# Routing slot tables packed four experts to the partition axis, plus PE warm-up matmuls, later attention-weight loads and retuned filler budgets

A Trainium2 kernel in Tile, reviewed for correctness before it was run.

## The reference

~~~python
import numpy as np
import jax
import jax.numpy as jnp
def _softmax(x, axis=-1):
    return jax.nn.softmax(x, axis=axis)
def _gelu(x):
    return jax.nn.gelu(x, approximate=True)
def _silu(x):
    return jax.nn.silu(x)
def _sigmoid(x):
    return jax.nn.sigmoid(x)
def _layernorm(x, axis=-1, eps=1e-05):
    m = jnp.mean(x, axis=axis, keepdims=True)
    v = jnp.var(x, axis=axis, keepdims=True)
    return (x - m) / jnp.sqrt(v + eps)
def _scatter_add(tgt, idx, src, axis=0):
    return tgt.at[idx].add(src)
def _segment_sum(src, seg, n):
    return jax.ops.segment_sum(src, seg, n)
kernel_name = 'mk_macaron_d1_jaxref_r8_9a9d88'
def setup_inputs(seed: int=0):
    np.random.seed(seed)
    _w = jnp.asarray
    def _L0_attn_setup():
        import jax, jax.numpy as jnp
        import numpy as np
        B, T, C = (2, 256, 256)
        NH, NKV, HD = (16, 8, 32)
        SOFTCAP = 50.0
        ROPE_BASE = 10000.0
        def _rotate_half(x):
            x1, x2 = (x[..., :x.shape[-1] // 2], x[..., x.shape[-1] // 2:])
            return jnp.concatenate((-x2, x1), axis=-1)
        def _rope_cos_sin(t, head_dim, dtype):
            inv_freq = 1.0 / ROPE_BASE ** (jnp.arange(0, head_dim, 2, dtype=jnp.int32).astype(jnp.float32) / head_dim)
            pos = jnp.arange(t, dtype=jnp.float32)
            freqs = pos[:, None] * inv_freq[None, :]
            emb = jnp.concatenate((freqs, freqs), axis=-1)
            return (jnp.cos(emb).astype(dtype)[None, None], jnp.sin(emb).astype(dtype)[None, None])
        key = jax.random.key(seed)
        ks = jax.random.split(key, 5)
        s = 0.02
        return {'X': jax.random.normal(ks[0], (B, T, C), dtype=jnp.float32), 'Wq': jax.random.normal(ks[1], (C, NH * HD), dtype=jnp.float32) * s, 'Wk': jax.random.normal(ks[2], (C, NKV * HD), dtype=jnp.float32) * s, 'Wv': jax.random.normal(ks[3], (C, NKV * HD), dtype=jnp.float32) * s, 'Wo': jax.random.normal(ks[4], (NH * HD, C), dtype=jnp.float32) * s}
    _L0_attn_in = _L0_attn_setup()
    def _L0_ffn_setup():
        import jax, jax.numpy as jnp
        import numpy as np
        B, S, H = (2, 256, 256)
        E, K, F = (32, 4, 176)
        FS = 704
        EPS = 1e-06
        CAP = 128
        key = jax.random.key(seed)
        ks = jax.random.split(key, 10)
        s = 0.02
        return {'hidden_states': jax.random.normal(ks[0], (B, S, H), jnp.float32), 'w_norm': 1.0 + 0.02 * jax.random.normal(ks[1], (H,), jnp.float32), 'w_router': s * jax.random.normal(ks[2], (H, E), jnp.float32), 'w_gate': s * jax.random.normal(ks[3], (E, H, F), jnp.float32), 'w_up': s * jax.random.normal(ks[4], (E, H, F), jnp.float32), 'w_down': s * jax.random.normal(ks[5], (E, F, H), jnp.float32), 'sw_gate': s * jax.random.normal(ks[6], (H, FS), jnp.float32), 'sw_up': s * jax.random.normal(ks[7], (H, FS), jnp.float32), 'sw_down': s * jax.random.normal(ks[8], (FS, H), jnp.float32), 'w_shared_gate': s * jax.random.normal(ks[9], (H, 1), jnp.float32)}
    _L0_ffn_in = _L0_ffn_setup()
    _d = {'L0_attn_X': _L0_attn_in['X'], 'L0_attn_Wq': _L0_attn_in['Wq'], 'L0_attn_Wk': _L0_attn_in['Wk'], 'L0_attn_Wv': _L0_attn_in['Wv'], 'L0_attn_Wo': _L0_attn_in['Wo'], 'L0_ffn_w_norm': _L0_ffn_in['w_norm'], 'L0_ffn_w_router': _L0_ffn_in['w_router'], 'L0_ffn_w_gate': _L0_ffn_in['w_gate'], 'L0_ffn_w_up': _L0_ffn_in['w_up'], 'L0_ffn_w_down': _L0_ffn_in['w_down'], 'L0_ffn_sw_gate': _L0_ffn_in['sw_gate'], 'L0_ffn_sw_up': _L0_ffn_in['sw_up'], 'L0_ffn_sw_down': _L0_ffn_in['sw_down'], 'L0_ffn_w_shared_gate': _L0_ffn_in['w_shared_gate']}
    _x0 = _d['L0_attn_X']
    _d['L0_attn_X'] = jax.random.normal(jax.random.fold_in(jax.random.key(seed), 1), (16, 256, 256), dtype=_x0.dtype)
    del _x0
    return _d
def reference(L0_attn_X, L0_attn_Wq, L0_attn_Wk, L0_attn_Wv, L0_attn_Wo, L0_ffn_w_norm, L0_ffn_w_router, L0_ffn_w_gate, L0_ffn_w_up, L0_ffn_w_down, L0_ffn_sw_gate, L0_ffn_sw_up, L0_ffn_sw_down, L0_ffn_w_shared_gate):
    def _L0_attn_ref(X, Wq, Wk, Wv, Wo):
        import jax, jax.numpy as jnp
        import numpy as np
        B, T, C = (2, 256, 256)
        NH, NKV, HD = (16, 8, 32)
        SOFTCAP = 50.0
        ROPE_BASE = 10000.0
        def _rotate_half(x):
            x1, x2 = (x[..., :x.shape[-1] // 2], x[..., x.shape[-1] // 2:])
            return jnp.concatenate((-x2, x1), axis=-1)
        def _rope_cos_sin(t, head_dim, dtype):
            inv_freq = 1.0 / ROPE_BASE ** (jnp.arange(0, head_dim, 2, dtype=jnp.int32).astype(jnp.float32) / head_dim)
            pos = jnp.arange(t, dtype=jnp.float32)
            freqs = pos[:, None] * inv_freq[None, :]
            emb = jnp.concatenate((freqs, freqs), axis=-1)
            return (jnp.cos(emb).astype(dtype)[None, None], jnp.sin(emb).astype(dtype)[None, None])
        b, t, c = X.shape
        n_rep = NH // NKV
        q = (X @ Wq).reshape(b, t, NH, HD).transpose(0, 2, 1, 3)
        k = (X @ Wk).reshape(b, t, NKV, HD).transpose(0, 2, 1, 3)
        v = (X @ Wv).reshape(b, t, NKV, HD).transpose(0, 2, 1, 3)
        cos, sin = _rope_cos_sin(t, HD, X.dtype)
        q = q * cos + _rotate_half(q) * sin
        k = k * cos + _rotate_half(k) * sin
        k = jnp.repeat(k, n_rep, axis=1)
        v = jnp.repeat(v, n_rep, axis=1)
        scale = 256.0 ** (-0.5)
        att = jnp.einsum('bhqd,bhkd->bhqk', q, k) * scale
        att = SOFTCAP * jnp.tanh(att / SOFTCAP)
        causal = jnp.tril(jnp.ones((t, t), dtype=bool))
        att = jnp.where(causal[None, None], att, -jnp.inf)
        att = jax.nn.softmax(att, axis=-1)
        y = jnp.einsum('bhqk,bhkd->bhqd', att, v)
        y = y.transpose(0, 2, 1, 3).reshape(b, t, NH * HD)
        return y @ Wo
    def _L0_ffn_ref(hidden_states, w_norm, w_router, w_gate, w_up, w_down, sw_gate, sw_up, sw_down, w_shared_gate):
        import jax, jax.numpy as jnp
        import numpy as np
        B, S, H = (2, 256, 256)
        E, K, F = (32, 4, 176)
        FS = 704
        EPS = 1e-06
        CAP = 128
        inp = hidden_states
        xf = inp.astype(jnp.float32)
        var = jnp.mean(xf * xf, axis=-1, keepdims=True)
        x = (w_norm * (xf * jax.lax.rsqrt(var + EPS))).astype(inp.dtype)
        Bq, Sq, Hq = x.shape
        x = x.reshape(-1, Hq)
        T = Bq * Sq
        logits = x @ w_router
        probs = jax.nn.softmax(logits.astype(jnp.float32), axis=-1)
        w_topk, sel = jax.lax.top_k(probs, K)
        w_topk = w_topk.astype(x.dtype)
        flat_e = sel.reshape(-1)
        order = jnp.argsort(flat_e)
        sorted_e = flat_e[order]
        counts = jnp.zeros((E,), jnp.int32).at[flat_e].add(1)
        starts = jnp.cumsum(counts) - counts
        pos = jnp.arange(T * K) - starts[sorted_e]
        tok = order // K
        valid = pos < CAP
        dest = jnp.where(valid, pos, CAP)
        buf = jnp.zeros((E, CAP + 1, Hq), x.dtype).at[sorted_e, dest].set(x[tok])
        buf = buf[:, :CAP]
        g = jnp.einsum('ech,ehf->ecf', buf, w_gate)
        u = jnp.einsum('ech,ehf->ecf', buf, w_up)
        y = jnp.einsum('ecf,efh->ech', jax.nn.silu(g) * u, w_down)
        wv = w_topk.reshape(-1)[order] * valid.astype(x.dtype)
        gath = y[sorted_e, jnp.minimum(pos, CAP - 1)]
        out = jnp.zeros((T, Hq), x.dtype).at[tok].add(gath * wv[:, None])
        sh = jax.nn.silu(x @ sw_gate) * (x @ sw_up) @ sw_down
        sh = jax.nn.sigmoid(x @ w_shared_gate) * sh
        out = out + sh
        return inp + out.reshape(Bq, Sq, Hq)
    x = L0_attn_X
    x = x + 0.5 * _L0_ffn_ref(_layernorm(x, axis=-1), L0_ffn_w_norm, L0_ffn_w_router, L0_ffn_w_gate, L0_ffn_w_up, L0_ffn_w_down, L0_ffn_sw_gate, L0_ffn_sw_up, L0_ffn_sw_down, L0_ffn_w_shared_gate)
    x = x + _L0_attn_ref(_layernorm(x, axis=-1), L0_attn_Wq, L0_attn_Wk, L0_attn_Wv, L0_attn_Wo)
    x = x + 0.5 * _L0_ffn_ref(_layernorm(x, axis=-1), L0_ffn_w_norm, L0_ffn_w_router, L0_ffn_w_gate, L0_ffn_w_up, L0_ffn_w_down, L0_ffn_sw_gate, L0_ffn_sw_up, L0_ffn_sw_down, L0_ffn_w_shared_gate)
    return x
_drawn_inputs = setup_inputs
def setup_inputs(seed=0):
    import zlib
    import numpy as np
    out = dict(_drawn_inputs(seed))
    spreads = {}
    factors = {'L0_attn_Wq': 8.0,
     'L0_attn_Wk': 8.0,
     'L0_attn_Wv': 3.769,
     'L0_attn_Wo': 3.772,
     'L0_ffn_w_norm': 8.0,
     'L0_ffn_w_router': 8.0,
     'L0_ffn_w_gate': 8.0,
     'L0_ffn_w_up': 8.0,
     'L0_ffn_w_down': 8.0,
     'L0_ffn_sw_gate': 6.956,
     'L0_ffn_sw_up': 6.87,
     'L0_ffn_sw_down': 6.856,
     'L0_ffn_w_shared_gate': 8.0}
    for name, (base, spread) in spreads.items():
        noise = np.random.default_rng([zlib.crc32(name.encode()), seed]).standard_normal(out[name].shape)
        drawn = base * np.exp(spread * noise) if base else spread * noise
        out[name] = jnp.asarray(drawn.astype(out[name].dtype))
    for name, factor in factors.items():
        out[name] = (out[name] * factor).astype(out[name].dtype)
    return out
~~~

## The kernel before

This version passed the check below.

~~~python
from contextlib import ExitStack
import numpy as np
import concourse.bass as bass
import concourse.tile as tile
from concourse import mybir
from concourse._compat import with_exitstack
F32 = mybir.dt.float32
BF16 = mybir.dt.bfloat16
I32 = mybir.dt.int32
AF = mybir.ActivationFunctionType
ALU = mybir.AluOpType
AX = mybir.AxisListType
PSUM = bass.MemoryType.PSUM
DRAM = bass.MemoryType.DRAM
P = 128
NB, T, C = 16, 256, 256
NTOK = NB * T
NT = NTOK // P
GT = 4
NG = NT // GT
GW = GT * P
NH, NKV, HD = 16, 8, 32
E, TOPK, F = 32, 4, 176
FR = 64
FE = F - FR
FS = 704
FC = [(0, 128), (128, 128), (256, 128), (384, 128), (512, 128), (640, FR)]
CAP = 128
LN_EPS = 1e-5
RMS_EPS = 1e-6
SOFTCAP = 50.0
QK_SCALE = 256.0 ** -0.5
TINY = float(np.finfo(np.float32).tiny)
XW = C + E
ET = mybir.EngineType
ROUTE_FILL, SLOT_FILL, FIRST_FILL, EXPERT_FILL, SUM_FILL, PROJECT_FILL = 3.0, 2.5, 6.0, 2.4, 17.0, 1.5
LAST_FILL = 8.0
SPARE = (1.0, 0.0, 3.0, 4.0)
PROJECT_PIECES = ((2, 1), (0, 2), (2, 1), (0, 0))
_COLS = {}
_n = 0
for _name, _w in [("ident", P), ("cos", T), ("sin", T), ("triu", P), ("iota", CAP),
                  ("ustrict", NT), ("last", P), ("slot", 1), ("spare", 1), ("base", 1)]:
    _COLS[_name] = (_n, _w)
    _n += _w
NCONST = _n
def _constants():
    k = np.zeros((P, NCONST), np.float32)
    def put(name, value):
        o, w = _COLS[name]
        k[: value.shape[0], o : o + w] = value
    put("ident", np.eye(P))
    inv = (1.0 / np.float32(10000.0) ** (np.arange(0, HD, 2).astype(np.float32) / np.float32(HD))).astype(np.float32)
    freqs = np.arange(T, dtype=np.float32)[:, None] * inv[None, :]
    emb = np.concatenate([freqs, freqs], -1)
    put("cos", np.tile(np.cos(emb).T, (P // HD, 1)))
    sign = np.where(np.arange(HD) < HD // 2, -1.0, 1.0)
    put("sin", np.tile(np.sin(emb).T * sign[:, None], (P // HD, 1)))
    put("triu", np.triu(np.ones((P, P))))
    put("iota", np.tile(np.arange(CAP) + 0.5, (P, 1)))
    put("ustrict", np.triu(np.ones((NT, NT)), 1))
    last = np.zeros((NT, P))
    last[NT - 1] = 1.0
    put("last", last)
    p = np.arange(P)[:, None]
    put("slot", p + 0.5)
    put("spare", p + NTOK - P)
    put("base", p * P)
    return k
@with_exitstack
def macaron_kernel(ctx: ExitStack, tc: tile.TileContext, X, Wq, Wk, Wv, Wo, w_norm, w_router, w_gate, w_up,
                   w_down, sw_gate, sw_up, sw_down, w_shared_gate, consts, out):
    nc = tc.nc
    xf = X.rearrange("b t c -> (b t) c")
    of = out.rearrange("b t c -> (b t) c")
    ctx.enter_context(tc.manual_schedule(engines={ET.PE}))
    cpool = ctx.enter_context(tc.tile_pool(name="consts", bufs=1))
    dram = ctx.enter_context(tc.tile_pool(name="dram", bufs=1, space=DRAM))
    stat = ctx.enter_context(tc.tile_pool(name="stat", bufs=3))
    rows = ctx.enter_context(tc.tile_pool(name="rows", bufs=2))
    big = ctx.enter_context(tc.tile_pool(name="big", bufs=2, space=PSUM))
    ps1 = ctx.enter_context(tc.tile_pool(name="ps1", bufs=2, space=PSUM))
    kc = cpool.tile([P, NCONST], F32, name="kc")
    x = cpool.tile([P, NT, C], F32, name="x")
    def load_x(g):
        nc.sync.dma_start(
            x[:, g * GT : (g + 1) * GT, :], xf[g * GW : (g + 1) * GW, :].rearrange("(t p) c -> p t c", p=P)
        )
    load_x(0)
    nc.sync.dma_start(kc[:, 0:P], consts[:, 0:P])
    def const(name, parts=P):
        o, w = _COLS[name]
        return kc[:parts, o : o + w]
    ident = const("ident")
    cosb = const("cos").unsqueeze(1).to_broadcast([P, 2, T])
    sinb = const("sin").unsqueeze(1).to_broadcast([P, 2, T])
    slot = const("slot")
    zero = cpool.tile([P, XW], F32, name="zero")
    nc.gpsimd.memset(zero, 0.0)
    power = cpool.tile([P, GT], F32, name="power")
    nc.gpsimd.memset(power, -0.5)
    wnorm = cpool.tile([P, 2], F32, name="wnorm")
    nc.sync.dma_start(wnorm, w_norm.rearrange("(c p) -> p c", p=P))
    wr = cpool.tile([P, 2, E + 1], F32, name="wr")
    nc.sync.dma_start(wr[:, :, 0:E], w_router.rearrange("(c p) e -> p c e", p=P))
    nc.sync.dma_start(wr[:, :, E : E + 1], w_shared_gate.rearrange("(c p) e -> p c e", p=P))
    sw = cpool.tile([P, 2, 2 * FS], F32, name="sw")
    swv = [w.rearrange("(c p) f -> p c f", p=P) for w in (sw_gate, sw_up)]
    f0 = FC[-1][0]
    for s in range(2):
        nc.sync.dma_start(sw[:, :, s * f0 : (s + 1) * f0], swv[s][:, :, 0:f0])
        nc.sync.dma_start(sw[:, :, 2 * f0 + s * FR : 2 * f0 + (s + 1) * FR], swv[s][:, :, f0:FS])
    load_x(1)
    swd = cpool.tile([P, len(FC), C], F32, name="swd")
    nc.sync.dma_start(swd[:, 0:5, :], sw_down[0:640, :].rearrange("(c p) d -> p c d", p=P))
    nc.sync.dma_start(swd[0:64, 5, :], sw_down[640:FS, :])
    for g in range(2, NG):
        load_x(g)
    nc.sync.dma_start(kc[:, P:], consts[:, P:])
    triu = cpool.tile([P, P], BF16, name="triu")
    nc.vector.tensor_copy(triu, const("triu"))
    wq = cpool.tile([P, 2, 2, 2, P], F32, name="wq")
    for c in range(2):
        for m in range(2):
            for s in range(2):
                nc.sync.dma_start(
                    wq[:, c, m, s].rearrange("p (i d) -> p i d", d=HD),
                    Wq[c * P : (c + 1) * P, m * 256 : (m + 1) * 256]
                    .rearrange("p (i s d) -> p s i d", s=2, d=HD)[:, s],
                )
    wk = cpool.tile([P, 2, C], F32, name="wk")
    nc.sync.dma_start(wk, Wk.rearrange("(c p) d -> p c d", p=P))
    wv = cpool.tile([P, 2, C], F32, name="wv")
    nc.sync.dma_start(wv, Wv.rearrange("(c p) d -> p c d", p=P))
    wo = cpool.tile([P, 2, 2, C], F32, name="wo")
    for m in range(2):
        for i in range(4):
            nc.sync.dma_start(
                wo[HD * i : HD * (i + 1), m],
                Wo.rearrange("(m i s d) c -> m i d s c", m=2, i=4, s=2)[m, i],
            )
    ones = cpool.tile([P, HD], F32, name="ones")
    nc.gpsimd.memset(ones, 1.0)
    xnT = cpool.tile([P, 2, NTOK], F32, name="xnT")
    mask = cpool.tile([P, E, NT], BF16, name="mask")
    gate = cpool.tile([P, NT], F32, name="gate")
    xtab, acc = [], []
    for n in range(2):
        xt_ = dram.tile([NTOK + CAP, XW], F32, name=f"xtab{n}")
        nc.sync.dma_start(xt_[NTOK:, :], zero)
        xtab.append(xt_)
        acc.append(dram.tile([NTOK + CAP, C], F32, name=f"acc{n}"))
    def clear(n):
        r = (NTOK + CAP) // P
        tc.keep_in_program_order(
            nc.sync.dma_start(
                acc[n].rearrange("(p r) d -> p r d", r=r), zero[:, 0:C].unsqueeze(1).to_broadcast([P, r, C])
            )
        )
    def moments(g):
        mv = stat.tile([P, GT, 2], F32, name="mv", bufs=5)
        for t in range(GT):
            st = stat.tile([P, 6], F32, name="st")
            nc.vector.bn_stats(st, x[:, g * GT + t, :])
            nc.vector.bn_aggr(mv[:, t, :], st)
        s1 = stat.tile([P, GT], F32, name="s1", bufs=5)
        nc.gpsimd.tensor_scalar_add(s1, mv[:, :, 1], LN_EPS)
        nc.gpsimd.tensor_tensor(s1, s1, power, ALU.pow)
        return mv, s1
    def route(n, g):
        mv, s1 = moments(g)
        s2 = stat.tile([P, GT], F32, name="s2", bufs=5)
        nc.gpsimd.tensor_mul(s2, s1, s1)
        nc.gpsimd.tensor_mul(s2, s2, mv[:, :, 1])
        nc.gpsimd.tensor_scalar_add(s2, s2, RMS_EPS)
        nc.gpsimd.tensor_tensor(s2, s2, power, ALU.pow)
        nc.gpsimd.tensor_mul(s2, s2, s1)
        xa = stat.tile([P, GT], F32, name="xa", bufs=5)
        nc.gpsimd.tensor_scalar(xa, s1, 0.5, 1.0, ALU.mult, ALU.add)
        xb = stat.tile([P, GT], F32, name="xb", bufs=5)
        nc.gpsimd.tensor_mul(xb, s1, mv[:, :, 0])
        nc.gpsimd.tensor_scalar_mul(xb, xb, -0.5)
        yield 0.0
        xr = rows.tile([P, GT, XW], F32, name="xr")
        for t in range(GT):
            i = g * GT + t
            nc.vector.tensor_scalar(
                xr[:, t, 0:C], x[:, i, :], mv[:, t, 0:1], s2[:, t : t + 1], ALU.subtract, ALU.mult
            )
        yield 0.0
        for h in range(GT // 2):
            pt = ps1.tile([P, 2, 2, P], F32, tag="mm", name="pt")
            for j in range(2):
                t = 2 * h + j
                for c in range(2):
                    nc.tensor.transpose(pt[:, c, j, :], xr[:, t, c * P : (c + 1) * P], ident)
            i0 = (g * GT + 2 * h) * P
            for c in range(2):
                nc.scalar.activation(
                    xnT[:, c, i0 : i0 + 2 * P], pt[:, c].rearrange("p j t -> p (j t)"), AF.Identity,
                    scale=wnorm[:, c : c + 1],
                )
            yield 0.5
            if h == 0:
                for t in range(GT):
                    i = g * GT + t
                    nc.scalar.activation(
                        x[:, i, :], x[:, i, :], AF.Identity, bias=xb[:, t : t + 1], scale=xa[:, t : t + 1]
                    )
                yield 0.0
        pl = ps1.tile([P, GT, E + 1], F32, tag="mm", name="pl")
        for t in range(GT):
            i = g * GT + t
            for c in range(2):
                nc.tensor.matmul(
                    pl[:, t, :], lhsT=xnT[:, c, i * P : (i + 1) * P], rhs=wr[:, c, :], start=(c == 0), stop=(c == 1)
                )
        lg = stat.tile([P, GT, E + 1], F32, name="lg", bufs=2)
        nc.vector.tensor_copy(lg, pl)
        nc.vector.tensor_copy(gate[:, g * GT : (g + 1) * GT], lg[:, :, E])
        mx = stat.tile([P, GT, 1], F32, name="mx")
        nc.vector.tensor_reduce(mx[:, :, 0], lg[:, :, 0:E], AX.X, ALU.max)
        ex = stat.tile([P, GT, E], F32, name="ex", bufs=2)
        nc.vector.tensor_sub(ex, lg[:, :, 0:E], mx.to_broadcast([P, GT, E]))
        yield 1.9
        nc.scalar.activation(ex, ex, AF.Exp)
        yield 0.0
        tot = stat.tile([P, GT, 1], F32, name="tot")
        nc.vector.tensor_reduce(tot[:, :, 0], ex, AX.X, ALU.add)
        nc.vector.reciprocal(tot, tot)
        pr = stat.tile([P, GT, E + 4], F32, name="pr", bufs=2)
        nc.vector.memset(pr[:, :, E : E + 4], -1.0)
        nc.vector.tensor_mul(ex, ex, tot.to_broadcast([P, GT, E]))
        nc.vector.scalar_tensor_tensor(pr[:, :, 0:E], ex, TINY, ex, ALU.is_ge, ALU.mult)
        nc.gpsimd.tensor_copy(xr[:, :, C:XW], pr[:, :, 0:E])
        nc.sync.dma_start(xtab[n][g * GW : (g + 1) * GW, :].rearrange("(t p) c -> p t c", p=P), xr)
        top = stat.tile([P, GT, 8], F32, name="top")
        hit = stat.tile([P, GT, E + 4], F32, name="hit", bufs=2)
        for t in range(GT):
            nc.vector.max(top[:, t, :], pr[:, t, 0:E])
        nc.vector.memset(top[:, :, TOPK:8], -1.0)
        for t in range(GT):
            nc.vector.match_replace(hit[:, t, :], top[:, t, :], pr[:, t, :], 2.0)
        nc.vector.tensor_single_scalar(
            mask[:, :, g * GT : (g + 1) * GT], hit[:, :, 0:E].rearrange("p t e -> p e t"), 1.5, ALU.is_gt
        )
        yield 0.0
    def slots(pool, idx, q):
        EG = 8
        iota = const("iota", NT).unsqueeze(1).to_broadcast([NT, EG, CAP])
        pc = big.tile([P, EG, P], F32, tag="big", name="pc")
        for e in range(EG):
            nc.tensor.matmul(pc[:NT, e, :], lhsT=mask[:, q * EG + e, :], rhs=triu, start=True, stop=True)
        cum = pool.tile([NT, EG, P + 1], F32, name="cum")
        nc.scalar.copy(cum[:, :, 0:P], pc[:NT])
        nc.vector.tensor_copy(cum[:, :, P : P + 1], const("base", NT).unsqueeze(1).to_broadcast([NT, EG, 1]))
        cnt = pool.tile([NT, EG], F32, name="cnt")
        nc.vector.tensor_copy(cnt, cum[:, :, P - 1])
        yield 0.5
        px = ps1.tile([P, EG], F32, tag="mm", name="px")
        nc.tensor.matmul(px[:NT, :], lhsT=const("ustrict", NT), rhs=cnt, start=True, stop=True)
        lo = pool.tile([NT, EG], F32, name="lo")
        nc.vector.tensor_copy(lo, px[:NT, :])
        hi = pool.tile([NT, EG], F32, name="hi")
        nc.vector.tensor_add(hi, lo, cnt)
        yield 0.2
        pn = ps1.tile([P, EG], F32, tag="mm", name="pn")
        nc.tensor.matmul(pn, lhsT=const("last", NT), rhs=hi, start=True, stop=True)
        empty = pool.tile([P, EG], F32, name="empty")
        nc.vector.tensor_scalar(empty, pn, slot, const("spare"), ALU.is_le, ALU.mult)
        sel = pool.tile([NT, EG, CAP], F32, name="sel")
        nc.vector.tensor_tensor(sel, iota, lo.unsqueeze(2).to_broadcast([NT, EG, CAP]), ALU.is_ge)
        past = pool.tile([NT, EG, CAP], F32, name="past", bufs=1)
        nc.vector.tensor_tensor(past, iota, hi.unsqueeze(2).to_broadcast([NT, EG, CAP]), ALU.is_ge)
        nc.gpsimd.tensor_sub(sel, sel, past)
        nc.vector.tensor_add(cum[:, :, 0:P], cum[:, :, 0:P], lo.unsqueeze(2).to_broadcast([NT, EG, P]))
        yield 0.2
        row = pool.tile([P, EG], F32, name="row")
        for e0 in range(0, EG, 3):
            ne = min(3, EG - e0)
            pa = ps1.tile([P, 3, P + 1], F32, tag="mm", name="pa")
            for e in range(ne):
                nc.tensor.matmul(pa[:, e, :], lhsT=sel[:, e0 + e, :], rhs=cum[:, e0 + e, :], start=True, stop=True)
            le = pool.tile([P, 3, P], F32, name="le", bufs=1)
            nc.vector.tensor_single_scalar(le[:, :ne, :], pa[:, :ne, 0:P], slot, ALU.is_le)
            nc.vector.tensor_reduce(row[:, e0 : e0 + ne], le[:, :ne, :], AX.X, ALU.add)
            nc.vector.tensor_add(row[:, e0 : e0 + ne], row[:, e0 : e0 + ne], pa[:, :ne, P])
            if e0 + ne == EG:
                nc.vector.tensor_add(idx[:, q * EG : (q + 1) * EG], row, empty)
            yield 0.8
    def shared(pool, g, last):
        sg = stat.tile([P, GT], F32, name="sg")
        nc.scalar.activation(sg, gate[:, g * GT : (g + 1) * GT], AF.Tanh, scale=0.5)
        nc.vector.tensor_scalar(sg, sg, 1.0, 0.125, ALU.add, ALU.mult)
        act = pool.tile([P, len(FC), GW], F32, name="act")
        cols = slice(g * GW, (g + 1) * GW)
        for k, (f0, fw) in enumerate(FC):
            pg = big.tile([P, 2, GW], F32, tag="big", name="pg")
            if fw == P:
                at = [f0, FC[-1][0] + f0]
                a, b = pg[:, 0, :], pg[:, 1, :]
            else:
                at = [2 * f0]
                a, b = pg[0:fw, 0, :], pg[fw : 2 * fw, 0, :]
            for s, w0 in enumerate(at):
                for c in range(2):
                    nc.tensor.matmul(
                        pg[:, s, :], lhsT=sw[:, c, w0 : w0 + P], rhs=xnT[:, c, cols], start=(c == 0), stop=(c == 1)
                    )
            si = act[:fw, k, :]
            nc.scalar.activation(si, a, AF.Tanh, scale=0.5)
            nc.vector.scalar_tensor_tensor(si, si, 1.0, a, ALU.add, ALU.mult)
            nc.vector.tensor_mul(si, si, b)
            yield 1.7 * len(at)
        for t in range(GT):
            i = g * GT + t
            po = ps1.tile([P, C], F32, tag="mm", name="po")
            for k, (f0, fw) in enumerate(FC):
                nc.tensor.matmul(
                    po, lhsT=act[:fw, k, t * P : (t + 1) * P], rhs=swd[:fw, k, :], start=(k == 0),
                    stop=(k == len(FC) - 1),
                )
            nc.vector.scalar_tensor_tensor(x[:, i, :], po, sg[:, t : t + 1], x[:, i, :], ALU.mult, ALU.add)
            last(i)
            yield 2.6
    def expert(pool, n, e, idx):
        wgu = pool.tile([P, 2, 2 * F], F32, name="wgu", bufs=3)
        for s, w in enumerate((w_gate, w_up)):
            w = w[e].rearrange("(c p) f -> p c f", p=P)
            nc.sync.dma_start(wgu[:, :, s * FE : (s + 1) * FE], w[:, :, 0:FE])
            nc.sync.dma_start(wgu[:, :, 2 * FE + s * FR : 2 * FE + (s + 1) * FR], w[:, :, FE:F])
        wd = pool.tile([FE, 2, C], F32, name="wd", bufs=3)
        nc.sync.dma_start(wd[:, 0], w_down[e, 0:FE, :])
        nc.sync.dma_start(wd[0:FR, 1], w_down[e, FE:F, :])
        xg = pool.tile([P, XW], F32, name="xg", bufs=4)
        nc.gpsimd.indirect_dma_start(
            out=xg, out_offset=None, in_=xtab[n],
            in_offset=bass.IndirectOffsetOnAxis(ap=idx[:, e : e + 1], axis=0),
            bounds_check=NTOK + CAP - 1, oob_is_err=True,
        )
        pt = ps1.tile([P, 2, P], F32, tag="mm", name="pte")
        for c in range(2):
            nc.tensor.transpose(pt[:, c, :], xg[:, c * P : (c + 1) * P], ident)
        xgT = pool.tile([P, 2, P], F32, name="xgT", bufs=2)
        for c in range(2):
            nc.scalar.activation(xgT[:, c, :], pt[:, c, :], AF.Identity, scale=wnorm[:, c : c + 1])
        yield
        pg = ps1.tile([P, 3, P], F32, tag="aux", name="pge")
        for n_, w0, fw in ((0, 0, FE), (2, 2 * FE, 2 * FR), (1, FE, FE)):
            for c in range(2):
                nc.tensor.matmul(
                    pg[:fw, n_, :], lhsT=wgu[:, c, w0 : w0 + fw], rhs=xgT[:, c, :], start=(c == 0), stop=(c == 1)
                )
        si = pool.tile([FE, 2, P], F32, name="sie", bufs=2)
        a = pg[:FE].rearrange("p n t -> p t n")[:, :, 0:3:2].rearrange("p t n -> p n t")
        nc.scalar.activation(si, a, AF.Tanh, scale=0.5)
        nc.vector.scalar_tensor_tensor(si, si, 1.0, a, ALU.add, ALU.mult)
        nc.vector.tensor_mul(si[:, 0, :], si[:, 0, :], pg[:FE, 1])
        nc.vector.tensor_mul(si[:FR, 1, :], si[:FR, 1, :], pg[FR : 2 * FR, 2])
        yield
        po = ps1.tile([P, C], F32, tag="aux", name="poe")
        for k, fw in enumerate((FE, FR)):
            nc.tensor.matmul(po, lhsT=si[:fw, k, :], rhs=wd[:fw, k, :], start=(k == 0), stop=(k == 1))
        y = pool.tile([P, C], F32, name="y", bufs=2)
        nc.vector.tensor_scalar(y, po, xg[:, C + e : C + e + 1], 0.25, ALU.mult, ALU.mult)
        nc.gpsimd.indirect_dma_start(
            out=acc[n], out_offset=bass.IndirectOffsetOnAxis(ap=idx[:, e : e + 1], axis=0),
            in_=y, in_offset=None, bounds_check=NTOK + CAP - 1, oob_is_err=True, compute_op=ALU.add,
        )
        yield
    def read_sums(pool, n, g, bufs):
        a = pool.tile([P, GT, C], F32, name="a", bufs=bufs)
        nc.sync.dma_start(a, acc[n][g * GW : (g + 1) * GW, :].rearrange("(t p) c -> p t c", p=P))
        return a
    def add_sums(g, a):
        nc.gpsimd.tensor_add(x[:, g * GT : (g + 1) * GT, :], x[:, g * GT : (g + 1) * GT, :], a)
    made = [[] for _ in range(NG)]
    def project(pool, g):
        a = read_sums(pool, 0, g, 1)
        yield 0.0
        add_sums(g, a)
        yield 0.0
        mv, s1 = moments(g)
        hb = stat.tile([P, GT], F32, name="hb")
        nc.gpsimd.tensor_mul(hb, s1, mv[:, :, 0])
        nc.gpsimd.tensor_scalar_mul(hb, hb, -1.0)
        yield 0.0
        for t in range(GT):
            nc.scalar.activation(
                a[:, t, :], x[:, g * GT + t, :], AF.Identity, bias=hb[:, t : t + 1], scale=s1[:, t : t + 1]
            )
        yield 0.0
        hT = pool.tile([P, 2, GW], F32, name="hT")
        for p in range(GT // 2):
            pt = ps1.tile([P, 2, 2, P], F32, tag="mm", name="pta")
            for j in range(2):
                t = 2 * p + j
                for c in range(2):
                    nc.tensor.transpose(pt[:, c, j, :], a[:, t, c * P : (c + 1) * P], ident)
            nc.scalar.copy(
                hT[:, :, 2 * p * P : 2 * (p + 1) * P].rearrange("p c (j t) -> p c j t", t=P), pt
            )
            yield 0.5
        def turned(dst, weights):
            pq = ps1.tile([P, GW], F32, tag="mm", name="pq")
            for c in range(2):
                nc.tensor.matmul(pq, lhsT=weights[:, c, :], rhs=hT[:, c, :], start=(c == 0), stop=(c == 1))
            qs = pool.tile([P, 2, T], F32, name="qs", bufs=2)
            nc.vector.stream_shuffle(
                qs.rearrange("p b t -> p (b t)"), pq, [(d + HD // 2) % HD for d in range(HD)]
            )
            dst = dst.rearrange("p (b t) -> p b t", t=T)
            nc.vector.tensor_mul(dst, pq.rearrange("p (b t) -> p b t", t=T), cosb)
            nc.gpsimd.tensor_mul(qs, qs, sinb)
            nc.gpsimd.tensor_add(dst, dst, qs)
        qT = pool.tile([P, 2, 2, GW], F32, name="qT", bufs=2)
        kT = pool.tile([P, 2, GW], F32, name="kT", bufs=2)
        made[g] += [qT, kT]
        for m in range(2):
            turned(kT[:, m, :], wk[:, :, m * P : (m + 1) * P])
            yield 1.75
            for s in range(2):
                turned(qT[:, m, s, :], wq[:, :, m, s, :])
                yield 1.75
            if m == 0:
                v = pool.tile([P, GT, NKV, HD], F32, name="v", bufs=2)
                made[g].append(v)
                for p in range(GT // 2):
                    pv = ps1.tile([P, 2, C], F32, tag="mm", name="pv")
                    for j in range(2):
                        t = 2 * p + j
                        for c in range(2):
                            nc.tensor.matmul(
                                pv[:, j, :], lhsT=hT[:, c, t * P : (t + 1) * P], rhs=wv[:, c, :], start=(c == 0),
                                stop=(c == 1),
                            )
                    nc.vector.tensor_copy(
                        v[:, 2 * p : 2 * (p + 1)].rearrange("p j h d -> p j (h d)"), pv
                    )
                    yield 1.75
    def scores(pool, u, qT, kT):
        _, b, m = u
        t0 = b * T
        made = []
        for k0, w in ((0, T), (P, P)):
            dst = pool.tile([P, 4, 2, w], F32, name=f"p{w}", bufs=2)
            sc = [big.tile([P, 2, 2 * T], F32, tag="big", name="sc") for _ in range(2)]
            for i in range(4):
                r = slice(HD * i, HD * (i + 1))
                nc.tensor.matmul(
                    sc[i // 2][:, i % 2, 0 : 2 * w].rearrange("p (s t) -> p s t", s=2),
                    lhsT=kT[r, m, t0 + k0 : t0 + k0 + P], rhs=qT[r, m, :, t0 + T - w : t0 + T],
                    start=True, stop=True,
                )
            parts = [dst[:, 2 * h : 2 * h + 2].rearrange("p j s t -> p j (s t)") for h in range(2)]
            for h in range(2):
                nc.scalar.activation(parts[h], sc[h][:, :, 0 : 2 * w], AF.Tanh, scale=QK_SCALE / SOFTCAP)
            for h in range(2):
                nc.scalar.activation(parts[h], parts[h], AF.Exp, scale=SOFTCAP)
                diag = dst[:, 2 * h : 2 * h + 2, :, 0:P].rearrange("p j s t -> p (j s) t")
                nc.gpsimd.affine_select(
                    out=diag, in_=diag, compare_op=ALU.is_ge, fill=0.0,
                    base=0, pattern=[[0, 4], [1, P]], channel_multiplier=-1,
                )
            made.append(dst)
            yield made
    def values(pool, u, v, pa, pb, yT):
        _, b, m = u
        y = ps1.tile([P, 2, T], F32, tag="aux", name="y")
        den = ps1.tile([P, 2, T], F32, tag="aux", name="den")
        for late in range(2):
            for dst in (den, y):
                for i in range(4):
                    r = slice(HD * i, HD * (i + 1))
                    w = ones if dst is den else v[:, 2 * b + late, 4 * m + i, :]
                    if late:
                        nc.tensor.matmul(dst[r, :, P:T], lhsT=w, rhs=pb[:, i], start=False, stop=True)
                    else:
                        nc.tensor.matmul(dst[r], lhsT=w, rhs=pa[:, i], start=True, stop=False)
        dT = pool.tile([P, 2 * T // HD, HD], F32, name="dT")
        nc.vector.transpose(dT.rearrange("p n d -> p (n d)"), den.rearrange("p s t -> p (s t)"))
        rc = stat.tile([P, 2 * T // HD, 1], F32, name="rc")
        nc.vector.reciprocal(rc, dT[:, :, 0:1])
        rb = pool.tile([P, 2 * T // HD, HD], F32, name="rb")
        nc.vector.transpose(rb, rc.to_broadcast([P, 2 * T // HD, HD]))
        nc.vector.tensor_mul(
            yT[:, m].rearrange("p s t -> p (s t)"), y.rearrange("p s t -> p (s t)"),
            rb.rearrange("p n d -> p (n d)"),
        )
    def project_out(g, b, yT):
        for qh in range(2):
            t = g * GT + 2 * b + qh
            po = ps1.tile([P, C], F32, tag="mm", name="poa")
            for c in range(4):
                nc.tensor.matmul(
                    po, lhsT=yT[:, c // 2, c % 2, qh * P : (qh + 1) * P], rhs=wo[:, c // 2, c % 2, :],
                    start=(c == 0), stop=(c == 3),
                )
            nc.vector.tensor_add(x[:, t, :], po, x[:, t, :])
    def advance(work, count=1):
        for _ in range(count if work else 0):
            next(work, None)
    class Fill:
        def __init__(self, pool, last=lambda i: None):
            self.ready = 0
            self.done = 0
            self.left = 0.0
            self.works = [shared(pool, g, last) for g in range(NG)]
        def step(self):
            if self.done >= min(self.ready, NG):
                return None
            cost = next(self.works[self.done], None)
            if cost is None:
                self.done += 1
                return self.step()
            return cost
        def take(self, us):
            self.left += us
            while self.left > 0:
                cost = self.step()
                if cost is None:
                    self.left = 0.0
                    return
                self.left -= cost
        def finish(self, groups):
            while self.done < groups and self.step() is not None:
                pass
    def feed_forward(n, pool, works, fill):
        for g, work in works.items():
            later = [works.get(g + d) for d in range(3)]
            next(work)
            if g == 0:
                next(later[1])
            fill.take(ROUTE_FILL)
            advance(work, 2)
            advance(later[1])
            fill.take(ROUTE_FILL)
            advance(work, 2)
            advance(later[2])
            fill.take(ROUTE_FILL)
            next(work)
            fill.ready = g + 1
        if n == 0:
            clear(0)
        idx = pool.tile([P, E], I32, name="idx")
        with tc.tile_pool(name=f"slots{n}", bufs=2, side="right") as sp:
            for q in range(0, E // 8, 2):
                works = [slots(sp, idx, q + j) for j in range(2)]
                while works:
                    works = [w for w in works if next(w, None) is not None and (fill.take(SLOT_FILL) or True)]
        fill.take(FIRST_FILL)
        steps = [expert(pool, n, e, idx) for e in range(E)]
        for e in range(E + 2):
            for late in range(3):
                if 0 <= e - late < E:
                    next(steps[e - late], None)
            fill.take(EXPERT_FILL)
    sh = ctx.enter_context(tc.tile_pool(name="shared", bufs=1))
    fill = Fill(sh)
    proj = ExitStack()
    with tc.tile_pool(name="ffn0", bufs=1) as pool:
        first = {g: route(0, g) for g in range(NG)}
        advance(first[0], 2)
        feed_forward(0, pool, first, fill)
        clear(1)
        ordered = ExitStack()
        ordered.enter_context(tc.manual_schedule(engines={ET.DVE, ET.Activation, ET.Pool}))
        pp = proj.enter_context(tc.tile_pool(name="proj", bufs=1, side="right", reuse_waits="tile"))
        projects = {0: project(pp, 0)}
        next(projects[0])
        fill.take(SUM_FILL)
        advance(projects[0], 2)
        fill.take(FIRST_FILL)
        next(projects[0])
        fill.take(PROJECT_FILL)
        advance(projects[0], 2)
        fill.finish(2)
        projects[1] = project(pp, 1)
        for k in range(8):
            advance(projects[1], k in (0, 2, 4, 6))
            advance(projects[0])
            fill.take(PROJECT_FILL)
        advance(projects[1], 2)
        projects[2] = project(pp, 2)
        next(projects[2])
    def store(i, tiles=1):
        nc.sync.dma_start(
            of[i * P : (i + tiles) * P, :].rearrange("(t p) c -> p t c", p=P), x[:, i : i + tiles, :]
        )
    sums, late = {}, []
    def end(i, engine=nc.vector):
        if i // GT in sums:
            engine.tensor_add(x[:, i, :], x[:, i, :], sums[i // GT][:, i % GT, :])
            store(i)
        else:
            late.append(i)
    fill2 = Fill(sh, end)
    units = [(g, b, m) for g in range(NG) for b in range(2) for m in range(2)]
    with tc.tile_pool(name="attn", bufs=1, reuse_waits="tile") as pool:
        probs, outs, routing = {}, {}, {}
        def spare_time(us):
            (fill if fill.done < NG else fill2).take(us)
        for k in range(len(units) + 2):
            g, j = divmod(k, 4)
            u = units[k] if k < len(units) else None
            mine, ahead = projects.get(g + 1), projects.get(g + 2)
            def unit_values():
                if 1 <= k <= len(units):
                    d = units[k - 1]
                    if d[2] == 0:
                        outs[d[:2]] = pool.tile([P, 2, 2, T], F32, name="yT")
                    values(pool, d, made[d[0]][2], *probs.pop(d), outs[d[:2]])
            if u:
                parts = scores(pool, u, *made[g][:2])
                next(parts)
            if k >= 2 and units[k - 2][2] == 1:
                d = units[k - 2][:2]
                project_out(*d, outs.pop(d))
            advance(mine, PROJECT_PIECES[j][0])
            if mine is None and j % 2 == 0:
                unit_values()
            if u:
                probs[u] = next(parts)
            if j == 0:
                advance(routing.get(g - 2))
            if j == 2:
                advance(routing.get(g - 2))
            if j == 3:
                advance(ahead)
            if mine is not None or j % 2:
                unit_values()
            if j == 3:
                advance(routing.get(g - 1))
            spare_time(SPARE[j])
            advance(mine, PROJECT_PIECES[j][1])
            if j == 1 and g >= 1:
                routing[g - 1] = route(1, g - 1)
                next(routing[g - 1])
                advance(routing.get(g - 2))
                fill2.ready = max(g - 1, 0)
            if j == 2:
                advance(routing.get(g - 1))
                advance(routing.get(g - 2))
            if j == 0:
                advance(routing.get(g - 2))
            fill.finish(min(g + 3, NG))
            if j == 3:
                advance(ahead, 2)
            elif j < 2:
                advance(ahead)
            if j == 3 and g + 3 < NG:
                projects[g + 3] = project(pp, g + 3)
                next(projects[g + 3])
        advance(routing[NG - 2], 2)
        advance(routing[NG - 1])
        fill2.ready = NG - 1
        fill2.take(LAST_FILL)
        ordered.close()
    proj.close()
    with tc.tile_pool(name="ffn1", bufs=1, reuse_waits="tile") as pool:
        feed_forward(1, pool, {NG - 1: routing[NG - 1]}, fill2)
        begun = fill2.done
        with tc.tile_pool(name="sums", bufs=1, side="right", reuse_waits="tile") as sp:
            for g in range(NG):
                sums[g] = read_sums(sp, 1, g, NG)
            for g in range(begun):
                add_sums(g, sums[g])
                store(g * GT, GT)
            for i in late:
                if i // GT >= begun:
                    end(i, nc.gpsimd)
            fill2.finish(NG)
_INS = ["L0_attn_X", "L0_attn_Wq", "L0_attn_Wk", "L0_attn_Wv", "L0_attn_Wo", "L0_ffn_w_norm", "L0_ffn_w_router",
        "L0_ffn_w_gate", "L0_ffn_w_up", "L0_ffn_w_down", "L0_ffn_sw_gate", "L0_ffn_sw_up", "L0_ffn_sw_down",
        "L0_ffn_w_shared_gate"]
def kernel(**inputs):
    import concourse.bacc as bacc
    from concourse.bass_utils import run_bass_kernel_spmd
    nc = bacc.Bacc("TRN2", target_bir_lowering=False, num_devices=1)
    arrays, args = {}, []
    given = {name: np.ascontiguousarray(inputs[name]) for name in _INS}
    given["constants"] = _constants()
    for name, a in given.items():
        arrays[f"in_{name}"] = a
        args.append(nc.dram_tensor(f"in_{name}", a.shape, mybir.dt.from_np(a.dtype), kind="ExternalInput").ap())
    args.append(nc.dram_tensor("out_0", (NB, T, C), F32, kind="ExternalOutput").ap())
    with tile.TileContext(nc) as tc:
        macaron_kernel(tc, *args)
    return run_bass_kernel_spmd(nc, [arrays], core_ids=[0]).results[0]["out_0"]
~~~

## The change

The slot computation used only 32 of 128 partitions, one per token tile. The new version stacks four experts in 32-partition blocks, so its vector work covers all lanes and its matmuls use column and row tiles of the PE array. All four slot generators now advance together, with filler work between steps. Dummy matmuls on a zero tile warm the PE at the start, the first input load is split in two, and the attention weights load only after routing.

~~~diff
--- before.py
+++ after.py
@@ -32,16 +32,18 @@
 QK_SCALE = 256.0 ** -0.5
 TINY = float(np.finfo(np.float32).tiny)
 XW = C + E
 ET = mybir.EngineType
-ROUTE_FILL, SLOT_FILL, FIRST_FILL, EXPERT_FILL, SUM_FILL, PROJECT_FILL = 3.0, 2.5, 6.0, 2.4, 17.0, 1.5
+ROUTE_FILL, SLOT_FILL, FIRST_FILL, EXPERT_FILL, SUM_FILL, PROJECT_FILL = 3.0, 1.7, 6.0, 2.4, 17.0, 1.5
 LAST_FILL = 8.0
+MASK_FILL, ROW_FILL = 4.0, 3.2
+WARM = (16, 3)
 SPARE = (1.0, 0.0, 3.0, 4.0)
 PROJECT_PIECES = ((2, 1), (0, 2), (2, 1), (0, 0))
 _COLS = {}
 _n = 0
 for _name, _w in [("ident", P), ("cos", T), ("sin", T), ("triu", P), ("iota", CAP),
-                  ("ustrict", NT), ("last", P), ("slot", 1), ("spare", 1), ("base", 1)]:
+                  ("ustrict", P), ("last", P), ("block", P // NT), ("slot", 1), ("spare", 1), ("base", 1)]:
     _COLS[_name] = (_n, _w)
     _n += _w
 NCONST = _n
 def _constants():
@@ -57,16 +59,16 @@
     sign = np.where(np.arange(HD) < HD // 2, -1.0, 1.0)
     put("sin", np.tile(np.sin(emb).T * sign[:, None], (P // HD, 1)))
     put("triu", np.triu(np.ones((P, P))))
     put("iota", np.tile(np.arange(CAP) + 0.5, (P, 1)))
-    put("ustrict", np.triu(np.ones((NT, NT)), 1))
-    last = np.zeros((NT, P))
-    last[NT - 1] = 1.0
-    put("last", last)
     p = np.arange(P)[:, None]
+    blocks = np.kron(np.eye(P // NT), np.ones((NT, NT)))
+    put("ustrict", blocks * np.triu(np.ones((P, P)), 1))
+    put("last", np.tile(p % NT == NT - 1, (1, P)))
+    put("block", p // NT == np.arange(P // NT))
     put("slot", p + 0.5)
     put("spare", p + NTOK - P)
-    put("base", p * P)
+    put("base", p % NT * P)
     return k
 @with_exitstack
 def macaron_kernel(ctx: ExitStack, tc: tile.TileContext, X, Wq, Wk, Wv, Wo, w_norm, w_router, w_gate, w_up,
                    w_down, sw_gate, sw_up, sw_down, w_shared_gate, consts, out):
@@ -81,13 +83,13 @@
     big = ctx.enter_context(tc.tile_pool(name="big", bufs=2, space=PSUM))
     ps1 = ctx.enter_context(tc.tile_pool(name="ps1", bufs=2, space=PSUM))
     kc = cpool.tile([P, NCONST], F32, name="kc")
     x = cpool.tile([P, NT, C], F32, name="x")
-    def load_x(g):
-        nc.sync.dma_start(
-            x[:, g * GT : (g + 1) * GT, :], xf[g * GW : (g + 1) * GW, :].rearrange("(t p) c -> p t c", p=P)
-        )
-    load_x(0)
+    def load_x(g, parts=1):
+        for i in range(g * GT, (g + 1) * GT, GT // parts):
+            j = i + GT // parts
+            nc.sync.dma_start(x[:, i:j, :], xf[i * P : j * P, :].rearrange("(t p) c -> p t c", p=P))
+    load_x(0, 2)
     nc.sync.dma_start(kc[:, 0:P], consts[:, 0:P])
     def const(name, parts=P):
         o, w = _COLS[name]
         return kc[:parts, o : o + w]
@@ -119,29 +121,35 @@
     nc.sync.dma_start(kc[:, P:], consts[:, P:])
     triu = cpool.tile([P, P], BF16, name="triu")
     nc.vector.tensor_copy(triu, const("triu"))
     wq = cpool.tile([P, 2, 2, 2, P], F32, name="wq")
-    for c in range(2):
+    wk = cpool.tile([P, 2, C], F32, name="wk")
+    wv = cpool.tile([P, 2, C], F32, name="wv")
+    wo = cpool.tile([P, 2, 2, C], F32, name="wo")
+    def load_attention():
+        for c in range(2):
+            for m in range(2):
+                for s in range(2):
+                    tc.keep_in_program_order(nc.sync.dma_start(
+                        wq[:, c, m, s].rearrange("p (i d) -> p i d", d=HD),
+                        Wq[c * P : (c + 1) * P, m * 256 : (m + 1) * 256]
+                        .rearrange("p (i s d) -> p s i d", s=2, d=HD)[:, s],
+                    ))
+        for w, given in ((wk, Wk), (wv, Wv)):
+            tc.keep_in_program_order(nc.sync.dma_start(w, given.rearrange("(c p) d -> p c d", p=P)))
         for m in range(2):
-            for s in range(2):
-                nc.sync.dma_start(
-                    wq[:, c, m, s].rearrange("p (i d) -> p i d", d=HD),
-                    Wq[c * P : (c + 1) * P, m * 256 : (m + 1) * 256]
-                    .rearrange("p (i s d) -> p s i d", s=2, d=HD)[:, s],
-                )
-    wk = cpool.tile([P, 2, C], F32, name="wk")
-    nc.sync.dma_start(wk, Wk.rearrange("(c p) d -> p c d", p=P))
-    wv = cpool.tile([P, 2, C], F32, name="wv")
-    nc.sync.dma_start(wv, Wv.rearrange("(c p) d -> p c d", p=P))
-    wo = cpool.tile([P, 2, 2, C], F32, name="wo")
-    for m in range(2):
-        for i in range(4):
-            nc.sync.dma_start(
-                wo[HD * i : HD * (i + 1), m],
-                Wo.rearrange("(m i s d) c -> m i d s c", m=2, i=4, s=2)[m, i],
-            )
+            for i in range(4):
+                tc.keep_in_program_order(nc.sync.dma_start(
+                    wo[HD * i : HD * (i + 1), m],
+                    Wo.rearrange("(m i s d) c -> m i d s c", m=2, i=4, s=2)[m, i],
+                ))
     ones = cpool.tile([P, HD], F32, name="ones")
     nc.gpsimd.memset(ones, 1.0)
+    def warm(count):
+        pw = ps1.tile([P, C], F32, tag="aux", name="pw")
+        for _ in range(count):
+            nc.tensor.matmul(pw, lhsT=zero[:, 0:P], rhs=zero[:, 0:C], start=True, stop=True)
+    warm(WARM[0])
     xnT = cpool.tile([P, 2, NTOK], F32, name="xnT")
     mask = cpool.tile([P, E, NT], BF16, name="mask")
     gate = cpool.tile([P, NT], F32, name="gate")
     xtab, acc = [], []
@@ -245,50 +253,62 @@
             mask[:, :, g * GT : (g + 1) * GT], hit[:, :, 0:E].rearrange("p t e -> p e t"), 1.5, ALU.is_gt
         )
         yield 0.0
     def slots(pool, idx, q):
-        EG = 8
-        iota = const("iota", NT).unsqueeze(1).to_broadcast([NT, EG, CAP])
-        pc = big.tile([P, EG, P], F32, tag="big", name="pc")
-        for e in range(EG):
-            nc.tensor.matmul(pc[:NT, e, :], lhsT=mask[:, q * EG + e, :], rhs=triu, start=True, stop=True)
-        cum = pool.tile([NT, EG, P + 1], F32, name="cum")
-        nc.scalar.copy(cum[:, :, 0:P], pc[:NT])
-        nc.vector.tensor_copy(cum[:, :, P : P + 1], const("base", NT).unsqueeze(1).to_broadcast([NT, EG, 1]))
-        cnt = pool.tile([NT, EG], F32, name="cnt")
+        EG, NI = 8, P // NT
+        NB_ = EG // NI
+        iota = const("iota").unsqueeze(1).to_broadcast([P, NB_, CAP])
+        block = [slice(NT * i, NT * (i + 1)) for i in range(NI)]
+        pc = ps1.tile([P, NB_, P], F32, tag="mm", name="pc")
+        for h in range(NB_):
+            for i in range(NI):
+                nc.tensor.matmul(
+                    pc[block[i], h, :], lhsT=mask[:, q * EG + NI * h + i, :], rhs=triu, start=True, stop=True
+                )
+        cum = pool.tile([P, NB_, P + 1], F32, name="cum")
+        nc.scalar.copy(cum[:, :, 0:P], pc)
+        nc.vector.tensor_copy(cum[:, :, P : P + 1], const("base").unsqueeze(1).to_broadcast([P, NB_, 1]))
+        cnt = pool.tile([P, NB_], F32, name="cnt")
         nc.vector.tensor_copy(cnt, cum[:, :, P - 1])
-        yield 0.5
-        px = ps1.tile([P, EG], F32, tag="mm", name="px")
-        nc.tensor.matmul(px[:NT, :], lhsT=const("ustrict", NT), rhs=cnt, start=True, stop=True)
-        lo = pool.tile([NT, EG], F32, name="lo")
-        nc.vector.tensor_copy(lo, px[:NT, :])
-        hi = pool.tile([NT, EG], F32, name="hi")
-        nc.vector.tensor_add(hi, lo, cnt)
+        yield 0.3
+        px = ps1.tile([P, NB_], F32, tag="mm", name="px")
+        nc.tensor.matmul(px, lhsT=const("ustrict"), rhs=cnt, start=True, stop=True)
+        lo = pool.tile([P, NB_, 1], F32, name="lo")
+        nc.vector.tensor_copy(lo[:, :, 0], px)
+        hi = pool.tile([P, NB_, 1], F32, name="hi")
+        nc.vector.tensor_add(hi[:, :, 0], lo[:, :, 0], cnt)
+        hib = pool.tile([P, NB_, NI], F32, name="hib")
+        nc.vector.tensor_mul(
+            hib, hi.to_broadcast([P, NB_, NI]), const("block").unsqueeze(1).to_broadcast([P, NB_, NI])
+        )
         yield 0.2
         pn = ps1.tile([P, EG], F32, tag="mm", name="pn")
-        nc.tensor.matmul(pn, lhsT=const("last", NT), rhs=hi, start=True, stop=True)
+        nc.tensor.matmul(pn, lhsT=const("last"), rhs=hib.rearrange("p h i -> p (h i)"), start=True, stop=True)
         empty = pool.tile([P, EG], F32, name="empty")
         nc.vector.tensor_scalar(empty, pn, slot, const("spare"), ALU.is_le, ALU.mult)
-        sel = pool.tile([NT, EG, CAP], F32, name="sel")
-        nc.vector.tensor_tensor(sel, iota, lo.unsqueeze(2).to_broadcast([NT, EG, CAP]), ALU.is_ge)
-        past = pool.tile([NT, EG, CAP], F32, name="past", bufs=1)
-        nc.vector.tensor_tensor(past, iota, hi.unsqueeze(2).to_broadcast([NT, EG, CAP]), ALU.is_ge)
+        sel = pool.tile([P, NB_, CAP], F32, name="sel")
+        nc.vector.tensor_tensor(sel, iota, lo.to_broadcast([P, NB_, CAP]), ALU.is_ge)
+        past = pool.tile([P, NB_, CAP], F32, name="past")
+        nc.vector.tensor_tensor(past, iota, hi.to_broadcast([P, NB_, CAP]), ALU.is_ge)
         nc.gpsimd.tensor_sub(sel, sel, past)
-        nc.vector.tensor_add(cum[:, :, 0:P], cum[:, :, 0:P], lo.unsqueeze(2).to_broadcast([NT, EG, P]))
+        nc.vector.tensor_add(cum[:, :, 0:P], cum[:, :, 0:P], lo.to_broadcast([P, NB_, P]))
         yield 0.2
-        row = pool.tile([P, EG], F32, name="row")
-        for e0 in range(0, EG, 3):
-            ne = min(3, EG - e0)
-            pa = ps1.tile([P, 3, P + 1], F32, tag="mm", name="pa")
-            for e in range(ne):
-                nc.tensor.matmul(pa[:, e, :], lhsT=sel[:, e0 + e, :], rhs=cum[:, e0 + e, :], start=True, stop=True)
-            le = pool.tile([P, 3, P], F32, name="le", bufs=1)
-            nc.vector.tensor_single_scalar(le[:, :ne, :], pa[:, :ne, 0:P], slot, ALU.is_le)
-            nc.vector.tensor_reduce(row[:, e0 : e0 + ne], le[:, :ne, :], AX.X, ALU.add)
-            nc.vector.tensor_add(row[:, e0 : e0 + ne], row[:, e0 : e0 + ne], pa[:, :ne, P])
-            if e0 + ne == EG:
-                nc.vector.tensor_add(idx[:, q * EG : (q + 1) * EG], row, empty)
-            yield 0.8
+        row = pool.tile([P, NB_, NI], F32, name="row")
+        for i0 in range(0, NI, 2):
+            pa = [ps1.tile([P, NB_, P + 1], F32, tag="aux", name="pa") for _ in range(2)]
+            for h in range(NB_):
+                for j in range(2):
+                    r = block[i0 + j]
+                    nc.tensor.matmul(pa[j][:, h, :], lhsT=sel[r, h, :], rhs=cum[r, h, :], start=True, stop=True)
+            for j in range(2):
+                at = row[:, :, i0 + j]
+                le = pool.tile([P, NB_, P], F32, name="le")
+                nc.vector.tensor_single_scalar(le, pa[j][:, :, 0:P], slot, ALU.is_le)
+                nc.vector.tensor_reduce(at, le, AX.X, ALU.add)
+                nc.vector.tensor_add(at, at, pa[j][:, :, P])
+            if i0 + 2 == NI:
+                nc.vector.tensor_add(idx[:, q * EG : (q + 1) * EG], row.rearrange("p h i -> p (h i)"), empty)
+            yield 0.5
     def shared(pool, g, last):
         sg = stat.tile([P, GT], F32, name="sg")
         nc.scalar.activation(sg, gate[:, g * GT : (g + 1) * GT], AF.Tanh, scale=0.5)
         nc.vector.tensor_scalar(sg, sg, 1.0, 0.125, ALU.add, ALU.mult)
@@ -533,22 +553,27 @@
                 next(later[1])
             fill.take(ROUTE_FILL)
             advance(work, 2)
             advance(later[1])
+            if n == 0 and g == 0:
+                warm(WARM[1])
             fill.take(ROUTE_FILL)
             advance(work, 2)
             advance(later[2])
+            fill.ready = g + 1
             fill.take(ROUTE_FILL)
             next(work)
-            fill.ready = g + 1
         if n == 0:
             clear(0)
+            load_attention()
         idx = pool.tile([P, E], I32, name="idx")
-        with tc.tile_pool(name=f"slots{n}", bufs=2, side="right") as sp:
-            for q in range(0, E // 8, 2):
-                works = [slots(sp, idx, q + j) for j in range(2)]
-                while works:
-                    works = [w for w in works if next(w, None) is not None and (fill.take(SLOT_FILL) or True)]
+        fill.take(MASK_FILL)
+        with tc.tile_pool(name=f"slots{n}", bufs=4, side="right") as sp:
+            works = [slots(sp, idx, q) for q in range(E // 8)]
+            for step in range(5):
+                for w in works:
+                    next(w)
+                    fill.take(SLOT_FILL if step < 3 else ROW_FILL)
         fill.take(FIRST_FILL)
         steps = [expert(pool, n, e, idx) for e in range(E)]
         for e in range(E + 2):
             for late in range(3):
~~~

## The check

The check is the build for the chip, then a run in the instruction-level simulator with its race detector on. The run must end, and the outputs must be finite and agree with the reference within bounds. The ways it can end:

A. it passes
B. a data race: two accesses to the same memory (SBUF, PSUM or DRAM) that nothing orders, a PSUM bank conflict among them
C. a semaphore race: a wait that different increments can meet, or an increment or clear that is not ordered with a wait and can change what the wait sees
D. deadlock or hang: instructions wait on each other for ever, whether the build finds the cycle, the simulator stops, or the run times out
E. NaN or inf turns up in an output or on the way
F. wrong values: finite, but they differ from the reference by more than the check allows
G. a read of memory that was never written or still holds another tile's data, or an access out of bounds
H. the build refuses the kernel: no space, an operand or instruction that the hardware rules do not allow, or a check of the builder such as low-precision accumulation
I. the chip stops the program with an error

## The review, before the run

**Block layout and constants.** `NT` is 32, so `NI` = 4 and `NB_` = 2. Partition 32i+k of column h holds tile k of expert `q * EG + NI * h + i`.
- `ustrict` is the strict upper triangle masked by `np.kron(np.eye(4), ones)`, so `px` is an exclusive prefix inside each block.
- `last` selects rows with p % 32 == 31, and `hib` keeps `hi` only in column i of its own block. `pn[:, 4h+i]` is therefore that expert's total.
- `row` and `hib` both flatten as `(h i)`, matching the `idx` column order.
- `base` is `(p % NT) * P`. An empty slot still gives 128 + p + NTOK − 128, a spare row.
- Widths agree: `ustrict` 128, `last` 128, `block` 4. The kernel input is the array `_constants()` returns.

**PSUM `pc`.** Eight matmuls write `pc[block[i], h, :]` at partitions 0, 32, 64 and 96, all in one bank. The Trainium skill's PSUM page says `start` clears bits, not data, over bank × quadrant. Each matmul is a closed group on its own columns, so nothing is lost. All 128 × 256 words are written before `nc.scalar.copy`. `values` already uses this column placement.

**PSUM `pa` (least trusted place).** The matmuls contract over K=32 from different row tiles, which may overlap in time. The PSUM page warns that different row tiles must not write one bank at once. Here j=0 and j=1 use separate `aux` tiles, each a bank of its own, and h=0 and h=1 on one bank share a row tile. The next pair needs both slots back, which waits for the DVE reads. Size is 2 × 129 × 4 = 1032 bytes, inside 2 KiB. `scores` already uses fp32 row tiles at 0 to 96.

**Slots and deadlock.** Each of `cum`, `cnt`, `lo`, `hi`, `hib`, `sel`, `empty` and `row` has four live tiles against `bufs=4`. `past` and `le` are consumed at once. Every `mm`, `aux` and `big` tile is consumed within the generator step that writes it, so, as long as the readers' own output slots are free, the fixed PE order cannot wait on later work. `pw` is written and never read. Its release depends only on its own matmuls.

**Generator counts.** `slots` yields 1+1+1+2 = 5 times against `range(5)`, and the last step writes `idx` before its yield. In `route`, the two advances before `fill.ready = g + 1` are steps 6 and 7. By then `xnT`, the rescaled `x` and `gate` are traced. Only `mask`, `xtab` and the top-k remain, and `shared` reads none of these. For n=1, `routing[7]` enters with two steps done, so its final `next(work)` is step 8, which exists.

**Filler budgets.** One group costs 29.1 and eight cost 232.8. About 221 has been handed out before `project(0)` takes moments, so group 0 is long finished. Later groups are forced by `fill.finish(min(g + 3, NG))`. `begun` and `late` cover any stopping point of `fill2`.

**Attention weights.** Their loads sit before every `project` in program order, so the reads depend on them. `keep_in_program_order` wraps a `sync.dma_start` just as `clear` does, and these DMAs wait on no later work.

**Input load.** `load_x(0, 2)` covers tiles 0–1 and 2–3. Other calls cover four tiles.

**Space.** `kc` grows by about 384 bytes per partition. The attention phase is the peak, about 209.5 kB of 212.99 kB usable (the SBUF page's 208 KiB). The slot pool shrinks from about 22.4 to 17.3 kB. PSUM stays at 4 + 2 + 2 banks.

**Numerics and uninitialised reads.** All counts are integers of a few thousand, exact in fp32. `sel` has at most one nonzero row per slot within a block. `zero` is memset before `warm`, and every column of `row` is written.

Chances: A 92%, B 1.5%, C 0.5%, D 1.5%, E 0.5%, F 1.5%, G 0.5%, H 1.5%, I 0.5%.

Forecast: A

## The result

The version passed the check. It also gave the right result on a Trainium2 chip.

## Which parts matter

Each of these was run through the same check:

- the change without its part at lines 249 to 290 (from `EG = 8`) of the kernel before: was refused by the build ("AssertionError: matmul output partition dimension mismatch: expected 128 (lhsT free dimension), but got 32 /   line 701, in kernel: macaron_kernel(tc, *args) /   line 577, in macaron_kernel: feed_forward(0, pool, first, fill)")
- the change without its part at lines 537 to 550 (from `fill.take(ROUTE_FILL)`) of the kernel before: was refused by the build ("  line 707, in kernel: with tile.TileContext(nc) as tc:")

## Why

**What the two runs decide.** They show that the parts depend on each other; they do not test the ordering of single accesses. With the old slot body, the build stopped with "expected 128 (lhsT free dimension), but got 32". In that body only the `px[:NT, :]` matmul pairs a 32-partition output with a 128-column stationary operand, since `ustrict` is now `P` wide. The constants and the slot body must therefore change together.

The second run restored the old lines 537 to 550 of `feed_forward`, up to and including the slot loop, and was refused at "with tile.TileContext(nc) as tc:". That part also holds the only call of `load_attention()`, so `wq`, `wk`, `wv` and `wo` would be read without any writer. This is the likeliest reason, but the printed text does not name it.

**Expert blocks.** Expert `q * EG + NI * h + i` sits on partitions 32i to 32i+31 of column h. `ustrict` is masked by `blocks`, so a prefix never crosses into another expert's block. `hib` multiplies by `block`, so `pn` column 4h+i sums one expert only. `hib` and `row` both flatten as `(h i)`, the order in which `idx` is written. An `(i h)` order would not match it (not run).

**`pc`.** The eight matmuls write separate quadrants and columns of one bank, each with `start=True, stop=True`. A later start clears status bits but not data, and no closed group accumulates again. `nc.scalar.copy` reads after all eight.

**`pa`.** The two row tiles of a pair go to `pa[0]` and `pa[1]`, separate one-bank tiles of 1032 bytes per partition. Matmuls h=0 and h=1 into one tile use the same rows `r`. One shared tile would have needed 2064 bytes, more than a bank, and would have put two row tiles into its first bank (not run).

**Four generators at once.** Each persistent tile has four live copies, and the pool has `bufs=4`. With two buffers, the order in the code would be as follows. The first generator's `cum` is written in its first step. The third generator's copy into `cum`, also in a first step, comes later. The third generator's `px` matmul comes later still, and the first generator's `pa` matmuls come last. The third copy would wait for a slot released only after the first `pa` matmuls. PE's fixed order puts those behind the third `px`, which needs the third `cum`. That would be a deadlock (not run).

**PSUM slots.** `pc`, `px`, `pn` and each `pa` pair are read in the same generator step that writes them. With four buffers for what their readers write, the release of their slots therefore waits on no PE work that comes later in the order.

**Earlier `fill.ready = g + 1`.** `route` has eight yields. In both calls of `feed_forward` seven are done when it sets `ready`: two before the loop body reaches the group, then 1+2+2. `xnT`, the rescaled `x` and `gate` are written by the sixth. Setting it ahead of the `fill.take(ROUTE_FILL)` that precedes the sixth and seventh could let `shared` be traced ahead of the write of `gate` (not run).

**Attention weights.** The loads are traced in `feed_forward(0, ...)`, before any `project`, so every matmul that reads them comes after its writer in the trace.

**Not settled.** No run isolates the warm-up matmuls, the split load or the filler budgets. Nothing shown says whether the version is faster.

## On a chip

The result states that this version was also right on a Trainium2 chip, so the packed row and column tiles worked there at least once. A simulator pass alone leaves open whether real overlap of row tiles collides in PSUM; the separate `pa` tiles in the code, and the row-tile rule the review cites, are the ground for expecting none. Nothing shown covers repeated runs or timing.

## The review in hindsight

The forecast was right. The deciding step was to follow the 32-partition block layout through `ustrict`, `hib`, `pn`, `row` and `idx`, and then to count slots: four live tiles against `bufs=4`, and both `aux` slots free after each pair. Counting the yields of `route` and `slots` closed the earlier `fill.ready` and the `range(5)` loop.

Two small flaws are real. The growth of `kc` is 96 columns for `ustrict` plus 4 for `block`, so 400 bytes, where the review wrote about 384. The attention-phase peak of "about 209.5 kB" was stated without its working, although it is the figure on which the space argument rests. The build's acceptance settles that the kernel fits, not that the figure is exact.

The review checked that `load_attention()` comes before every `project`. It did not say that this call is now the only writer of four weight tiles, which the second run with a part left out makes worth noticing.

## What to carry to other kernels

When a computation is repacked onto more partitions, check its constant matrices, output slices and flatten order as one set: the run with the old slot body was refused because one side had changed alone. When loads move into a function, confirm that it is called exactly once ahead of the first reader. When more generators run side by side on an engine with fixed order, count the live tiles per tag against `bufs`.
